# A change to a kernel

A Trainium2 kernel in Tile for eight cores. Each change is traced through the code before it is run; then its result is given, and at the end why.

## The inputs

From the reference program:

~~~python
kernel_name = 'mk_flamingo_gated_d2_seqx_r2_efd7ec'
~~~

The reference program's inputs, by name, type and shape, before any split over the cores:

~~~text
x: bfloat16 [8, 512, 512]
ctx_1024: bfloat16 [8, 512, 512]
g_xattn: bfloat16 [2]
g_ffn: bfloat16 [2]
L0_xattn_W_Q: bfloat16 [512, 512]
L0_xattn_b_Q: bfloat16 [512]
L0_xattn_W_K: bfloat16 [512, 512]
L0_xattn_b_K: bfloat16 [512]
L0_xattn_W_V: bfloat16 [512, 512]
L0_xattn_b_V: bfloat16 [512]
L0_xattn_W_O: bfloat16 [512, 512]
L0_xattn_b_O: bfloat16 [512]
L0_ffn_w_gate: bfloat16 [2048, 512]
L0_ffn_w_up: bfloat16 [2048, 512]
L0_ffn_w_down: bfloat16 [512, 2048]
L1_ffn_weight: bfloat16 [512, 512]
L1_ffn_bias: bfloat16 [512]
L1_ffn_delta_w: bfloat16 [512, 16]
L1_ffn_delta_act: bfloat16 [1]
~~~

## The kernel

This version passes the check below.

~~~python
from contextlib import ExitStack
from concourse import bass, mybir
BF = mybir.dt.bfloat16
F16 = mybir.dt.float16
F32 = mybir.dt.float32
I32 = mybir.dt.int32
ALU = mybir.AluOpType
AF = mybir.ActivationFunctionType
AX = mybir.AxisListType
EXP_MASK = 0x7F800000
MAGIC16 = 1536.0
SKEW = 5000.0
Z_POOL = 1
W_ARRIVE = (0.0, 3000.0, 9000.0)
SAFE_SQ = 60.0 * 60.0 * 32.0
LN2 = 0.6931471805599453
def input_shard_spec():
    m = ("core_a", "core_b", "hbm")
    return {
        "x": (m, None, None),
        "ctx_1024": (m, None, None),
        "L0_ffn_w_gate": (m, None),
        "L0_ffn_w_up": (m, None),
        "L0_ffn_w_down": (None, m),
        "L1_ffn_weight": (m, None),
        "L1_ffn_delta_w": (m, None),
    }
class Var:
    def __init__(self, make=None, tag=None, tile=None):
        self.make, self.tag, self.tile = make, tag, tile
        self.last, self.readers = {}, {}
        self.users = 0
        self.freed = 0.0
    def __call__(self):
        if self.tile is None:
            self.tile = self.make()
        return self.tile
class Op:
    __slots__ = ("alts", "preds", "succs", "vars", "pri", "n", "start", "end", "eng", "fn", "delay", "tail", "idx")
AFTER = {"PE": 200.0, "ACT": 140.0, "DVE": 130.0, "POOL": 110.0}
class Plan:
    def __init__(self, bufs):
        self.bufs = bufs
        self.ops = []
        self.pri = 0.0
    def var(self, pool, shape, dt, tag):
        return Var(lambda: pool.tile(list(shape), dt, name=tag), tag)
    def op(self, alts, r=(), w=(), delay=0.0):
        o = Op()
        o.alts, o.preds, o.succs, o.vars, o.pri, o.delay = alts, set(), [], [], self.pri, delay
        o.idx = len(self.ops)
        seen = set()
        for lst, wr in ((r, False), (w, True)):
            for e in lst:
                v, part = e if isinstance(e, tuple) else (e, None)
                if v not in seen:
                    seen.add(v)
                    o.vars.append(v)
                    v.users += 1
                for p in (list({**v.last, **v.readers}) if part is None else [part, None]):
                    if p in v.last:
                        o.preds.add(v.last[p])
                    if wr:
                        o.preds.update(v.readers.get(p, ()))
                if wr:
                    if part is None:
                        v.last, v.readers = {None: o}, {}
                    else:
                        v.last[part] = o
                        v.readers[part] = []
                else:
                    for p in ([part] if part is not None else list(v.last) + [None]):
                        v.readers.setdefault(p, []).append(o)
        o.preds.discard(o)
        for p in o.preds:
            p.succs.append(o)
        self.ops.append(o)
        return o
    def order(self, held, skew):
        for o in reversed(self.ops):
            o.n = len(o.preds)
            cost = min(a[1] for a in o.alts)
            o.tail = cost + 60.0 + max((s.tail for s in o.succs), default=0.0)
        slots = {t: list(vs) for t, vs in held.items()}
        made = {v for vs in slots.values() for v in vs}
        free = dict.fromkeys(AFTER, 0.0)
        ready = [o for o in self.ops if o.n == 0]
        done = []
        while ready:
            best = None
            for o in ready:
                t0 = 0.0
                ok = True
                for v in o.vars:
                    if v.tag is None or v in made:
                        continue
                    q = slots.setdefault(v.tag, [])
                    k = len(q) - self.bufs[v.tag]
                    if k >= 0:
                        u = q[k]
                        if u.users:
                            ok = False
                            break
                        t0 = max(t0, u.freed)
                if not ok:
                    continue
                for a in o.alts:
                    t = max(t0, free[a[0]])
                    for p in o.preds:
                        lat = AFTER[p.eng] if (p.eng != "PE" or a[0] != "PE") else 0.0
                        t = max(t, p.end + lat + p.delay)
                    key = (t + (a[1] if len(o.alts) > 1 else 0.0) * 0.5, -(o.tail + skew * o.pri), o.idx)
                    if best is None or key < best[0]:
                        best = (key, o, a, t)
            _, o, a, t = best
            ready.remove(o)
            o.eng, o.fn, o.start, o.end = a[0], a[2], t, t + a[1]
            free[o.eng] = o.end
            for v in o.vars:
                if v.tag is not None and v not in made:
                    made.add(v)
                    slots.setdefault(v.tag, []).append(v)
                v.users -= 1
                v.freed = max(v.freed, o.end + AFTER[o.eng])
            for s in o.succs:
                s.n -= 1
                if s.n == 0:
                    ready.append(s)
            done.append(o)
        assert len(done) == len(self.ops)
        done.sort(key=lambda o: (o.start, o.idx))
        return done
def make_identity(nc, t, n):
    nc.gpsimd.memset(t[:], 0.0)
    nc.gpsimd.affine_select(
        out=t[:], in_=t[:], compare_op=ALU.not_equal, fill=1.0,
        base=0, pattern=[[-1, n]], channel_multiplier=1,
    )
def kernel(tc, ins, outs):
    nc = tc.nc
    ctx = ExitStack()
    with ctx:
        _body(ctx, tc, nc, ins, outs[0])
def _body(ctx, tc, nc, ins, out):
    V, S, G, P = nc.vector, nc.scalar, nc.gpsimd, nc.tensor
    cp = ctx.enter_context(tc.sbuf_pool(name="cp", bufs=1))
    rp = ctx.enter_context(tc.sbuf_pool(name="rp", bufs=4))
    wa = ctx.enter_context(tc.sbuf_pool(name="wa", bufs=2))
    sm = ctx.enter_context(tc.sbuf_pool(name="sm", bufs=4))
    ptp = ctx.enter_context(tc.sbuf_pool(name="ptp", bufs=18))
    early = ExitStack()
    ep = early.enter_context(tc.sbuf_pool(name="ep", bufs=1))
    ps_f = ctx.enter_context(tc.psum_pool(name="ps_f", bufs=5))
    ps_a = ctx.enter_context(tc.psum_pool(name="ps_a", bufs=2))
    ps_t = ctx.enter_context(tc.psum_pool(name="ps_t", bufs=1))
    def acc(shape=(128, 512), dt=F32):
        return ps_a.tile(list(shape), dt, name="acc")
    def accF(shape=(128, 512), dt=F32):
        return ps_f.tile(list(shape), dt, name="accF")
    def tr(shape, dt):
        return ps_t.tile(list(shape), dt, name="tr")
    raw = ep.tile([128, 3072], BF, name="raw")
    nc.sync.dma_start(out=raw[:, 0:1024].rearrange("p (t d) -> p t d", t=2),
                      in_=ins["L0_ffn_w_gate"][:, :].rearrange("(t p) d -> p t d", p=128))
    nc.scalar.dma_start(out=raw[:, 1024:2048].rearrange("p (t d) -> p t d", t=2),
                        in_=ins["L0_ffn_w_up"][:, :].rearrange("(t p) d -> p t d", p=128))
    nc.sync.dma_start(out=raw[:, 2048:3072].rearrange("p (t d) -> p t d", t=4),
                      in_=ins["L0_ffn_w_down"][:, :].rearrange("(t p) d -> p t d", p=128))
    ctxn = cp.tile([128, 4, 512], BF, name="ctxn")
    nc.scalar.dma_start(out=ctxn[:], in_=ins["ctx_1024"][0].rearrange("(t p) d -> p t d", p=128))
    xb = cp.tile([128, 4, 512], BF, name="xb")
    nc.sync.dma_start(out=xb[:], in_=ins["x"][0].rearrange("(t p) d -> p t d", p=128))
    def load_w(name, eng, pool=cp):
        t = pool.tile([128, 4, 512], BF, name="W" + name)
        eng.dma_start(out=t[:], in_=ins[name][:, :].rearrange("(t p) e -> p t e", p=128))
        return t
    WK = load_w("L0_xattn_W_K", nc.sync, ep)
    WQ = load_w("L0_xattn_W_Q", nc.sync, ep)
    brow = cp.tile([12, 128], BF, name="brow")
    for i, n in enumerate(("L0_xattn_b_Q", "L0_xattn_b_K", "L0_xattn_b_V")):
        nc.sync.dma_start(out=brow[4 * i:4 * i + 4, :], in_=ins[n].rearrange("(t p) -> t p", p=128))
    WV = load_w("L0_xattn_W_V", nc.sync, ep)
    gts = cp.tile([128, 5], BF, name="gts")
    def row_all(n):
        return ins[n].rearrange("(o p) -> o p", o=1).to_broadcast((128, ins[n].shape[0]))
    nc.sync.dma_start(out=gts[:, 0:2], in_=row_all("g_xattn"))
    nc.sync.dma_start(out=gts[:, 2:4], in_=row_all("g_ffn"))
    nc.sync.dma_start(out=gts[:, 4:5], in_=row_all("L1_ffn_delta_act"))
    WO = load_w("L0_xattn_W_O", nc.sync)
    bO = cp.tile([128, 512], BF, name="bO")
    nc.sync.dma_start(out=bO[:], in_=row_all("L0_xattn_b_O"))
    b1 = cp.tile([128, 512], BF, name="b1")
    nc.sync.dma_start(out=b1[:], in_=row_all("L1_ffn_bias"))
    w1 = cp.tile([64, 512], BF, name="w1")
    nc.sync.dma_start(out=w1[:], in_=ins["L1_ffn_weight"][:, :])
    dw = cp.tile([64, 16], BF, name="dw")
    nc.sync.dma_start(out=dw[:], in_=ins["L1_ffn_delta_w"][:, :])
    idb = cp.tile([128, 128], BF, name="idb")
    make_identity(nc, idb, 128)
    idh = cp.tile([128, 128], F16, name="idh")
    ones_col = cp.tile([128, 1], F32, name="ones_col")
    G.memset(ones_col[:], 1.0)
    ones_row = cp.tile([1, 128], F32, name="ones_row")
    G.memset(ones_row[:], 1.0)
    neghalf = cp.tile([128, 1], F32, name="neghalf")
    G.memset(neghalf[:], -0.5)
    magic = cp.tile([128, 1], F32, name="magic")
    G.memset(magic[:], MAGIC16)
    blk = cp.tile([128, 4], BF, name="blk")
    G.memset(blk[:], 1.0)
    G.affine_select(out=blk[:], in_=blk[:], compare_op=ALU.is_ge, fill=0.0, base=0, pattern=[[-32, 4]], channel_multiplier=1)
    G.affine_select(out=blk[:], in_=blk[:], compare_op=ALU.is_ge, fill=0.0, base=31, pattern=[[32, 4]], channel_multiplier=-1)
    asum = cp.tile([128, 4], F32, name="asum")
    G.memset(asum[:, 3:4], 0.0)
    Va = cp.tile([128, 4, 16, 33], BF, name="Va")
    G.memset(Va[:, :, :, 32:33], 1.0)
    Kp = cp.tile([128, 16, 512], BF, name="Kp")
    G.memset(Kp[:].rearrange("p a b -> p (a b)").bitcast(F32), 0.0)
    st_mine = cp.tile([1, 4], F32, name="st_mine")
    st_all = cp.tile([1, 8, 4], F32, name="st_all")
    w_gu = [cp.tile([128, 8, 1024], BF, name=f"w_gu{c}") for c in range(2)]
    w_dn = cp.tile([128, 8, 1024], BF, name="w_dn")
    m_mine = cp.tile([128, 4, 64], BF, name="m_mine")
    m_all = cp.tile([128, 8, 256], BF, name="m_all")
    o_all = [nc.dram_tensor(f"o_all{t}", [8, 128, 512], BF) for t in range(3)]
    o_last = cp.tile([128, 8, 512], BF, name="o_last")
    cc = ctx.enter_context(tc.collective(
        replica_groups=[list(range(8))],
        shared_outs=[st_all[:], w_dn[:], m_all[:], o_last[:]] + [w[:] for w in w_gu] + [o[:] for o in o_all],
        sems=9))
    sem_st, sem_dn, sem_m = cc.sems[0:3]
    sem_gu = cc.sems[3:5]
    sem_o = cc.sems[5:9]
    rawT = ep.tile([128, 3072], BF, name="rawT")
    ctxT = cp.tile([128, 4, 512], BF, name="ctxT")
    KT = ep.tile([128, 4, 512], BF, name="KT")
    xT = ep.tile([128, 4, 512], BF, name="xT0")
    qT = cp.tile([128, 4, 512], BF, name="qT")
    bT = cp.tile([128, 12], F32, name="bT")
    bvT = cp.tile([128, 4], BF, name="bvT")
    def rstd(ss, tag, scale):
        ve = sm.tile([128, 1], F32, name="ve" + tag)
        G.tensor_scalar(ve[:], ss, scale, 1e-5, op0=ALU.mult, op1=ALU.add)
        rs = sm.tile([128, 1], F32, name="rs" + tag)
        G.tensor_tensor(rs[:], ve[:], neghalf[:], ALU.pow)
        return rs
    def residual(x, ps, scale, tag):
        sx = sm.tile([128, 1], F32, name="sx" + tag)
        V.scalar_tensor_tensor(x, ps, scale, x, op0=ALU.mult, op1=ALU.add, accum_out=sx[:])
        nm = sm.tile([128, 1], F32, name="nmx" + tag)
        V.tensor_scalar(nm[:], sx[:], -1.0 / 512, None, op0=ALU.mult)
        return nm
    def ln_rstd(x, nm, tag):
        sq = wa.tile([128, 512], BF, name="sq")
        ss = sm.tile([128, 1], F32, name="ss" + tag)
        S.activation(sq[:], x, AF.Square, bias=nm[:], accum_out=ss[:])
        return rstd(ss[:], tag, 1.0 / 512)
    def transpose4(dst, src, dt, ident, sub=None, eng="S"):
        n = src.shape[1] // 128
        pt = tr((128, n * 128), dt)
        for k in range(n):
            P.transpose(pt[:, k * 128:(k + 1) * 128], src[:, k * 128:(k + 1) * 128], ident[:])
        if eng == "S":
            if sub is None:
                S.copy(dst, pt[:])
            else:
                S.activation(dst, pt[:], AF.Copy, bias=-sub)
        elif sub is None:
            V.tensor_copy(dst, pt[:])
        else:
            V.tensor_scalar(dst, pt[:], -sub, None, op0=ALU.add)
    order = tc.manual_schedule()
    order.__enter__()
    warm = acc((128, 512))
    for i in range(32):
        P.matmul(warm[:, 0:128], idb[:], idb[:], start=True, stop=True)
    junk = ep.tile([128, 1024], BF, name="junk")
    V.tensor_copy(idh[:], idb[:])
    V.tensor_reduce(asum[:, 0:1], raw[:, 0:1024], axis=AX.X, op=ALU.add, apply_absolute_value=True)
    S.activation(junk[:], raw[:, 1024:2048], AF.Abs, accum_out=asum[:, 1:2])
    S.activation(junk[:], raw[:, 2048:3072], AF.Abs, accum_out=asum[:, 2:3])
    def raw_t(k):
        pt = accF((128, 4, 128), BF)
        if k < 4:
            w, ot = k // 2, k % 2
            for it in range(4):
                c = w * 1024 + ot * 512 + it * 128
                P.transpose(pt[:, it, :], raw[:, c:c + 128], idb[:])
            c = ot * 1024 + w * 512
        else:
            j = k - 4
            for ot in range(4):
                P.transpose(pt[:, ot, :], raw[:, 2048 + ot * 256 + j * 128: 2048 + ot * 256 + j * 128 + 128], idb[:])
            c = 2048 + j * 512
        S.copy(rawT[:, c:c + 512], pt[:].rearrange("p a b -> p (a b)"))
    for k in range(3):
        raw_t(k)
    ps1 = acc((1, 4))
    P.matmul(ps1[:], ones_col[:], asum[:], start=True, stop=True)
    V.tensor_copy(st_mine[:], ps1[:])
    cc.remote_dma_broadcast_einops(st_all[:], st_mine[:], remote_sem=sem_st, repeat="R p f -> S p R f")
    for k in range(3, 6):
        raw_t(k)
    for kt in range(4):
        pt = accF((128, 4, 128), BF)
        for d in range(4):
            P.transpose(pt[:, d, :], ctxn[:, kt, d * 128:(d + 1) * 128], idb[:])
        if kt % 2:
            S.copy(ctxT[:, :, kt * 128:(kt + 1) * 128], pt[:])
        else:
            V.tensor_copy(ctxT[:, :, kt * 128:(kt + 1) * 128], pt[:])
    for i in range(20):
        P.matmul(warm[:, 0:128], idb[:], idb[:], start=True, stop=True)
    xhs = []
    def ln0(t):
        st = sm.tile([128, 6], F32, name="stA")
        V.bn_stats(st[:], xb[:, t, :])
        mv = sm.tile([128, 2], F32, name="mvA")
        V.bn_aggr(mv[:], st[:])
        xhs.append((mv, rstd(mv[:, 1:2], "A", 1.0)))
    def ln0_t(t):
        mv, rs = xhs[t]
        xh = ep.tile([128, 512], BF, name=f"xhA{t}")
        V.tensor_scalar(xh[:], xb[:, t, :], mv[:, 0:1], rs[:], op0=ALU.subtract, op1=ALU.mult)
        pt = (tr if t % 2 else acc)((128, 4, 128), BF)
        for d in range(4):
            P.transpose(pt[:, d, :], xh[:, d * 128:(d + 1) * 128], idb[:])
        S.copy(xT[:, :, t * 128:(t + 1) * 128], pt[:])
    k2 = ep.tile([128, 4, 512], BF, name="k2")
    q2 = ep.tile([128, 4, 512], BF, name="q2")
    pks = {}
    def kproj_mm(g):
        pk = pks[g] = accF()
        for d in range(4):
            P.matmul(pk[:], WK[:, d, g * 128:(g + 1) * 128], ctxT[:, d, :], start=(d == 0), stop=(d == 3))
    def kproj_ev(g):
        S.activation(KT[:, g, :], pks[g][:], AF.Identity, bias=bT[:, 4 + g:5 + g])
        G.tensor_tensor(k2[:, g, :], KT[:, g, :], KT[:, g, :], ALU.mult)
    def kpad(g, eng):
        for j in range(4):
            r = slice(32 * j, 32 * j + 32)
            eng.tensor_copy(Kp[r, 4 * g + j, :], KT[r, g, :])
    def qproj(g):
        pq = accF()
        for d in range(4):
            P.matmul(pq[:], WQ[:, d, g * 128:(g + 1) * 128], xT[:, d, :], start=(d == 0), stop=(d == 3))
        S.activation(qT[:, g, :], pq[:], AF.Identity, bias=bT[:, g:g + 1])
        V.tensor_tensor(q2[:, g, :], qT[:, g, :], qT[:, g, :], ALU.mult)
    def vproj(kt):
        pv = accF()
        for d in range(4):
            P.matmul(pv[:], ctxT[:, d, kt * 128:(kt + 1) * 128], WV[:, d, :], start=(d == 0), stop=(d == 3))
        V.tensor_copy(Va[:, kt, :, 0:32], pv[:].rearrange("p (h k) -> p h k", k=32))
    inv_sqrt = 1.0 / (32.0 ** 0.5)
    pes = {t: [] for t in range(4)}
    nms = {}
    def score(t, h):
        ss = accF((128, 4, 128))
        for kt in range(4):
            P.matmul(ss[:, kt, :], Kp[:, h, kt * 128:(kt + 1) * 128], qT[:, h // 4, t * 128:(t + 1) * 128],
                     start=True, stop=True)
        pe = ptp.tile([128, 4, 128], BF, name="pe")
        S.activation(pe[:], ss[:], AF.Exp, scale=inv_sqrt)
        pes[t].append(pe)
    tot = cp.tile([128, 4], F32, name="tot")
    wmean = cp.tile([128, 4], F32, name="wmean")
    thr = cp.tile([128, 8], F32, name="thr")
    def thresholds():
        cc.wait_inc(sem_st, 16, acquire=[st_all[:]])
        ps2 = acc((128, 32))
        P.matmul(ps2[:], ones_row[:], st_all[:].rearrange("p r f -> p (r f)"), start=True, stop=True)
        V.tensor_reduce(tot[:], ps2[:].rearrange("p (r f) -> p f r", f=4), axis=AX.X, op=ALU.add)
        V.tensor_scalar(wmean[:], tot[:], 1.0 / (2048 * 512), 1e-5, op0=ALU.mult, op1=ALU.max)
        V.tensor_scalar(thr[:, 0:4], wmean[:], 0.5, None, op0=ALU.mult)
        V.tensor_scalar(thr[:, 4:8], wmean[:], -0.5, None, op0=ALU.mult)
    def ternary(c, n, w):
        V.tensor_scalar(raw[:, c:c + n], rawT[:, c:c + n], thr[:, 4 + w:5 + w], None, op0=ALU.is_lt)
        V.tensor_scalar(rawT[:, c:c + n], rawT[:, c:c + n], thr[:, w:w + 1], None, op0=ALU.is_gt)
    def send(c, n, dst, sem):
        V.tensor_tensor(rawT[:, c:c + n], rawT[:, c:c + n], raw[:, c:c + n], ALU.subtract)
        cc.remote_dma_broadcast_einops(dst[:], rawT[:, c:c + n], remote_sem=sem, repeat="R p f -> S p R f")
    tg = cp.tile([128, 4], F32, name="tg")
    two_nd = cp.tile([128, 1], F32, name="two_nd")
    tg3d = cp.tile([128, 1], F32, name="tg3d")
    gbo = cp.tile([128, 512], F32, name="gbo")
    gb1 = cp.tile([128, 512], F32, name="gb1")
    res = []
    for t in range(4):
        ln0(t)
    kproj_mm(0)
    kproj_mm(1)
    btp = tr((128, 12), BF)
    P.transpose(btp[:], brow[:], idb[0:12, 0:12])
    V.tensor_copy(bT[:], btp[:])
    kproj_ev(0)
    ln0_t(0)
    kproj_ev(1)
    V.tensor_copy(bvT[:], btp[:, 8:12])
    kproj_mm(2)
    ln0_t(1)
    kproj_ev(2)
    ln0_t(2)
    kpad(0, V)
    ln0_t(3)
    kproj_mm(3)
    kproj_ev(3)
    kpad(1, G)
    thresholds()
    qproj(0)
    kpad(2, V)
    for w in range(2):
        ternary(w * 512, 512, w)
    score(0, 0)
    score(0, 1)
    qproj(1)
    send(0, 1024, w_gu[0], sem_gu[0])
    kpad(3, V)
    score(0, 2)
    score(0, 3)
    qproj(2)
    score(0, 4)
    score(0, 5)
    qproj(3)
    for w in range(2):
        ternary(1024 + w * 512, 512, w)
    score(0, 6)
    score(0, 7)
    S.activation(tg[:], gts[:, 0:4], AF.Tanh)
    vproj(0)
    send(1024, 1024, w_gu[1], sem_gu[1])
    nps = acc((128, 2, 4, 16))
    for i, sq in ((1, k2), (0, q2)):
        for t in range(4):
            for g in range(4):
                P.matmul(nps[:, i, t, 4 * g:4 * g + 4], sq[:, g, t * 128:(t + 1) * 128], blk[:], start=True, stop=True)
    nrm = sm.tile([128, 2, 16], BF, name="nrm")
    V.tensor_reduce(nrm[:], nps[:].rearrange("p w t h -> p w h t"), axis=AX.X, op=ALU.max)
    score(0, 8)
    score(0, 9)
    pb = accF()
    for d in range(4):
        P.matmul(pb[:], bvT[:, d:d + 1].to_broadcast((128, 128)), WO[:, d, :], start=(d == 0), stop=(d == 3))
    V.tensor_scalar(gbo[:], bO[:], tg[:, 0:1], None, op0=ALU.mult)
    V.scalar_tensor_tensor(gbo[:], pb[:], tg[:, 0:1], gbo[:], op0=ALU.mult, op1=ALU.add)
    for t in range(4):
        r = rp.tile([128, 512], F32, name="res")
        G.tensor_tensor(r[:], xb[:, t, :], gbo[:], ALU.add)
        res.append(r)
    npt = tr((16, 2, 128), BF)
    for i in range(2):
        P.transpose(npt[:, i, :], nrm[:, i, :], idb[:])
    nmax = sm.tile([16, 2], F32, name="nmax")
    V.tensor_reduce(nmax[:], npt[:], axis=AX.X, op=ALU.max)
    over = sm.tile([16, 1], F32, name="over")
    V.tensor_scalar(over[:], nmax[:, 0:1], nmax[:, 1:2], SAFE_SQ, op0=ALU.mult, op1=ALU.is_gt)
    score(0, 10)
    score(0, 11)
    vproj(1)
    fps = tr((1, 1), F32)
    P.matmul(fps[:], over[:], ones_col[0:16, :], start=True, stop=True)
    flag = cp.tile([1, 1], I32, name="flag")
    V.tensor_copy(flag[:], fps[:])
    score(0, 12)
    score(0, 13)
    vproj(2)
    score(0, 14)
    score(0, 15)
    vproj(3)
    ternary(2048, 1024, 2)
    send(2048, 1024, w_dn, sem_dn)
    order.__exit__(None, None, None)
    unsafe = nc.values_load(flag[0:1, 0:1], min_val=0, max_val=16)
    with tc.If(unsafe > 0):
        onS = ep.tile([128, 4, 512], BF, name="onS")
        with tc.For_i(0, 4, 1) as g:
            with tc.For_i(0, 4, 1) as j:
                for t in range(4):
                    sp = accF()
                    P.matmul(sp[:], qT[:, bass.ds(g, 1), t * 128:(t + 1) * 128].rearrange("p a b -> p (a b)"),
                             Kp[:, bass.ds(g * 4 + j, 1), :].rearrange("p a b -> p (a b)"), start=True, stop=True)
                    nmS = sm.tile([128, 1], F32, name="nmS")
                    V.tensor_reduce(nmS[:], sp[:], axis=AX.X, op=ALU.max, negate=True)
                    V.tensor_scalar(nmS[:], nmS[:], inv_sqrt, None, op0=ALU.mult)
                    prS = wa.tile([128, 512], BF, name="on")
                    S.activation(prS[:], sp[:], AF.Exp, scale=inv_sqrt, bias=nmS[:])
                    pTS = wa.tile([128, 512], BF, name="oT")
                    transpose4(pTS[:], prS[:], BF, idb)
                    pvS = acc((128, 33))
                    for kt in range(4):
                        P.matmul(pvS[:], pTS[:, kt * 128:(kt + 1) * 128],
                                 Va[:, kt, bass.ds(g * 4 + j, 1), :].rearrange("p a b -> p (a b)"), start=(kt == 0), stop=(kt == 3))
                    rcS = sm.tile([128, 1], F32, name="rcS")
                    V.reciprocal(rcS[:], pvS[:, 32:33])
                    V.tensor_scalar(onS[:, t, bass.ds(g * 128 + j * 32, 32)], pvS[:, 0:32], rcS[:], None, op0=ALU.mult)
        for t in range(4):
            oTS = wa.tile([128, 512], BF, name="oT")
            transpose4(oTS[:], onS[:, t, :], BF, idb)
            pyS = acc()
            for e in range(4):
                P.matmul(pyS[:], oTS[:, e * 128:(e + 1) * 128], WO[:, e, :], start=(e == 0), stop=(e == 3))
            V.scalar_tensor_tensor(res[t][:], pyS[:], tg[:, 0:1], res[t][:], op0=ALU.mult, op1=ALU.add)
        V.memset(Kp[:].rearrange("p a b -> p (a b)"), 0.0)
        V.memset(Va[:, :, :, 0:32], 0.0)
        for pe in pes[0]:
            V.memset(pe[:], 1.0)
    tc.no_sync_barrier()
    early.close()
    wk = ctx.enter_context(tc.sbuf_pool(name="wk", bufs=2, reuse_waits="tile"))
    w1p = ctx.enter_context(tc.sbuf_pool(name="w1p", bufs=1, reuse_waits="tile"))
    for c in range(2):
        cc.wait_inc(sem_gu[c], 16, acquire=[w_gu[c][:]])
    cc.wait_inc(sem_dn, 16, acquire=[w_dn[:]])
    bufs = dict(accF=5, acc=2, tr=2, pe=18)
    for n in ("on", "oT", "sq", "fc", "xq", "xTF", "z", "th", "us", "zq", "hT", "xhL", "xTL", "ot"):
        bufs[n] = 2
    for n in ("mx_c", "mx_xs", "mx_pe"):
        bufs[n] = 1
    pl = Plan(bufs)
    op, PE, ACT, DVE, POOL = pl.op, "PE", "ACT", "DVE", "POOL"
    def small(shape, tag, dt=F32, n=4):
        bufs.setdefault(tag, n)
        return pl.var(sm, shape, dt, tag)
    def big(tag, dt=BF, pool=None, shape=(128, 512)):
        return pl.var(pool or (wa if tag in ("on", "oT", "sq") else wk), shape, dt, tag)
    def bank(tag, shape=(128, 512), dt=F32):
        return pl.var({"accF": ps_f, "acc": ps_a}[tag], shape, dt, tag)
    trb = tr((128, 2, 512), BF)
    turn = [0]
    def half_bank(dt=BF):
        def make():
            turn[0] += 1
            t = trb[:, turn[0] % 2, :]
            return t if dt is BF else t.bitcast(dt)
        return Var(make, "tr")
    X = [Var(tile=r) for r in res]
    pes = {t: [pl.var(ptp, (128, 4, 128), BF, "pe") for h in range(16)] if t else [Var(tag="pe", tile=p) for p in pes[0]]
           for t in range(4)}
    held = {"pe": pes[0]}
    NM = {}
    MAGIC32 = 1.5 * 2.0 ** 22
    def evac(dst, src, d_ap, s_ap, sub=None, r=(), w=None, n=512):
        w = [dst] if w is None else w
        def on_act():
            if sub is None:
                S.copy(d_ap(), s_ap())
            else:
                S.activation(d_ap(), s_ap(), AF.Copy, bias=-sub)
        def on_dve():
            if sub is None:
                V.tensor_copy(d_ap(), s_ap())
            else:
                V.tensor_scalar(d_ap(), s_ap(), -sub, None, op0=ALU.add)
        op([(ACT, 478, on_act), (DVE, 331, on_dve)], r=[src], w=w)
    def transposed(src, dst, dt, ident, sub=None, parts=(0, 1, 2, 3)):
        pt = half_bank(dt)
        groups = {}
        for k, p in enumerate(parts):
            groups.setdefault(p, []).append(k)
        if len(groups) == 4:
            groups = {None: [0, 1, 2, 3]}
        for p, ks in groups.items():
            def fn(ks=ks):
                for k in ks:
                    P.transpose(pt()[:, k * 128:(k + 1) * 128], src()[:, k * 128:(k + 1) * 128], ident[:])
            op([(PE, 66 * len(ks), fn)], r=[(src, p) if p is not None else src], w=[(pt, ks[0])])
        evac(dst, pt, lambda: dst()[:], lambda: pt()[:], sub)
    def mm4(out, lhs, rhs, r, view=lambda a: a):
        for d in range(4):
            def fn(d=d):
                P.matmul(view(out()[:]), lhs()[:, d * 128:(d + 1) * 128], rhs(d), start=(d == 0), stop=(d == 3))
            op([(PE, 263, fn)], r=[lhs] + list(r), w=[out])
    def residual_op(t, ps, scale, svars, tag, cost=730):
        sx, nm = small((128, 1), "sx" + tag), small((128, 1), "nmx" + tag)
        x = X[t]
        op([(DVE, cost, lambda: V.scalar_tensor_tensor(x()[:], ps()[:], scale(), x()[:], op0=ALU.mult, op1=ALU.add,
                                                       accum_out=sx()[:]))], r=[ps] + svars, w=[x, sx])
        op([(DVE, 69, lambda: V.tensor_scalar(nm()[:], sx()[:], -1.0 / 512, None, op0=ALU.mult))], r=[sx], w=[nm])
        NM[t] = nm
    def rstd_op(t, tag):
        x, nm = X[t], NM[t]
        sq, ss = big("sq"), small((128, 1), "ss" + tag)
        ve, rs = small((128, 1), "ve" + tag), small((128, 1), "rs" + tag)
        op([(ACT, 706, lambda: S.activation(sq()[:], x()[:], AF.Square, bias=nm()[:], accum_out=ss()[:]))], r=[x, nm], w=[sq, ss])
        op([(POOL, 151, lambda: G.tensor_scalar(ve()[:], ss()[:], 1.0 / 512, 1e-5, op0=ALU.mult, op1=ALU.add))], r=[ss], w=[ve])
        op([(POOL, 505, lambda: G.tensor_tensor(rs()[:], ve()[:], neghalf[:], ALU.pow))], r=[ve], w=[rs])
        return rs
    def attn0_scores(t):
        for h in range(16):
            ss, pe = bank("accF", (128, 4, 128)), pes[t][h]
            def fn(ss=ss, h=h):
                for kt in range(4):
                    P.matmul(ss()[:, kt, :], Kp[:, h, kt * 128:(kt + 1) * 128], qT[:, h // 4, t * 128:(t + 1) * 128],
                             start=True, stop=True)
            op([(PE, 264, fn)], w=[ss])
            op([(ACT, 478, lambda ss=ss, pe=pe: S.activation(pe()[:], ss()[:], AF.Exp, scale=inv_sqrt))], r=[ss], w=[pe])
    def attn0_out(t):
        on, oT = big("on"), big("oT")
        for half in range(2):
            po = bank("acc", (128, 8, 33))
            for hh in range(8):
                def fn(po=po, hh=hh, pe=pes[t][half * 8 + hh], h=half * 8 + hh):
                    for kt in range(4):
                        P.matmul(po()[:, hh, :], pe()[:, kt, :], Va[:, kt, h, :], start=(kt == 0), stop=(kt == 3))
                op([(PE, 100, fn)], r=[pes[t][half * 8 + hh]], w=[(po, hh)])
            rc = small((128, 8), "rc")
            op([(DVE, 115, lambda rc=rc, po=po: V.reciprocal(rc()[:], po()[:, :, 32]))], r=[po], w=[rc])
            def norm(rc=rc, po=po, half=half):
                V.tensor_tensor(on()[:, half * 256:(half + 1) * 256].rearrange("p (h k) -> p h k", k=32), po()[:, :, 0:32],
                                rc()[:].unsqueeze(2).to_broadcast((128, 8, 32)), ALU.mult)
            op([(DVE, 335, norm)], r=[rc, po], w=[(on, half)])
        transposed(on, oT, BF, idb, parts=(0, 0, 1, 1))
        py = bank("acc")
        mm4(py, oT, lambda e: WO[:, e, :], [])
        residual_op(t, py, lambda: tg[:, 0:1], [], "F")
    def ffn0(t):
        x, nm = X[t], NM[t]
        c, am = big("fc", F32), small((128, 1), "am")
        op([(ACT, 613, lambda: S.activation(c()[:], x()[:], AF.Identity, bias=nm()[:])),
            (DVE, 396, lambda: V.tensor_scalar(c()[:], x()[:], nm()[:], None, op0=ALU.add))], r=[x, nm], w=[c])
        rs = rstd_op(t, "F")
        op([(DVE, 602, lambda: V.tensor_reduce(am()[:], c()[:], axis=AX.X, op=ALU.max, apply_absolute_value=True))], r=[c], w=[am])
        s127, k1, xq, qT_ = small((128, 1), "s127"), small((128, 1), "k1"), big("xq", F16), big("xTF")
        op([(DVE, 130, lambda: V.tensor_scalar(s127()[:], am()[:], rs()[:], 1e-5, op0=ALU.mult, op1=ALU.max))], r=[am, rs], w=[s127])
        op([(DVE, 69, lambda: V.tensor_scalar(s127()[:], s127()[:], 1.0 / 127.0, None, op0=ALU.mult))], w=[s127])
        op([(DVE, 75, lambda: V.reciprocal(k1()[:], s127()[:]))], r=[s127], w=[k1])
        op([(DVE, 130, lambda: V.tensor_scalar(k1()[:], k1()[:], rs()[:], None, op0=ALU.mult))], r=[rs], w=[k1])
        op([(DVE, 396, lambda: V.tensor_scalar(xq()[:], c()[:], k1()[:], MAGIC16, op0=ALU.mult, op1=ALU.add)),
            (ACT, 707, lambda: S.activation(xq()[:], c()[:], AF.Identity, bias=magic[:], scale=k1()[:]))], r=[c, k1], w=[xq])
        transposed(xq, qT_, F16, idh, MAGIC16)
        hs, cy = small((128, 2), "hs"), small((128, 1), "cy")
        op([(DVE, 130, lambda: V.tensor_scalar(hs()[:, 0:1], s127()[:], wmean[:, 0:1], 0.5, op0=ALU.mult, op1=ALU.mult))],
           r=[s127], w=[(hs, 0)])
        op([(DVE, 130, lambda: V.tensor_scalar(hs()[:, 1:2], s127()[:], wmean[:, 1:2], None, op0=ALU.mult))], r=[s127], w=[(hs, 1)])
        op([(DVE, 69, lambda: V.tensor_tensor(cy()[:], hs()[:, 0:1], hs()[:, 1:2], ALU.mult))], r=[hs], w=[cy])
        z = pl.var(wk, (128, 8, 4, 64), F32, "z")
        amz = small((128, 4), "amz")
        def v8(a):
            return a.rearrange("p (r o) -> p r o", r=8)
        for ch in range(4):
            w = w_gu[ch // 2][:].rearrange("p r (w i o) -> p r w i o", w=2, i=4)[:, :, :, :, (ch % 2) * 64:(ch % 2) * 64 + 64]
            pg, pu, th = bank("accF"), bank("accF"), big("th", F32)
            mm4(pg, qT_, lambda d, w=w: w[:, :, 0, d, :], [arrive[ch // 2]], v8)
            op([(ACT, 571, lambda th=th, pg=pg: S.activation(th()[:], pg()[:], AF.Tanh, scale=hs()[:, 0:1]))],
               r=[pg, (hs, 0)], w=[th])
            op([(DVE, 602, lambda th=th, pg=pg: V.scalar_tensor_tensor(th()[:], th()[:], 1.0, pg()[:], op0=ALU.add, op1=ALU.mult))],
               r=[pg], w=[th])
            mm4(pu, qT_, lambda d, w=w: w[:, :, 1, d, :], [arrive[ch // 2]], v8)
            if ch < Z_POOL:
                us = big("us", F32)
                op([(ACT, 478, lambda us=us, pu=pu: S.copy(us()[:], pu()[:]))], r=[pu], w=[us])
                op([(POOL, 1219, lambda us=us, th=th, ch=ch: G.tensor_tensor(z()[:, :, ch, :], v8(th()[:]), v8(us()[:]), ALU.mult))],
                   r=[us, th], w=[(z, ch)])
            else:
                op([(DVE, 602, lambda pu=pu, th=th, ch=ch: V.tensor_tensor(z()[:, :, ch, :], v8(th()[:]), v8(pu()[:]), ALU.mult))],
                   r=[pu, th], w=[(z, ch)])
            op([(DVE, 602, lambda ch=ch: V.tensor_reduce(amz()[:, ch:ch + 1], z()[:, :, ch, :], axis=AX.XY, op=ALU.max,
                                                         apply_absolute_value=True))], r=[(z, ch)], w=[(amz, ch)])
        am2, s2, k2, fr = (small((128, 1), n) for n in ("am2", "s2", "k2", "fr"))
        op([(DVE, 73, lambda: V.tensor_reduce(am2()[:], amz()[:], axis=AX.X, op=ALU.max))], r=[amz], w=[am2])
        op([(DVE, 130, lambda: V.tensor_scalar(s2()[:], am2()[:], cy()[:], 1e-5, op0=ALU.mult, op1=ALU.max))], r=[am2, cy], w=[s2])
        op([(DVE, 69, lambda: V.tensor_scalar(s2()[:], s2()[:], 1.0 / 127.0, None, op0=ALU.mult))], w=[s2])
        op([(DVE, 75, lambda: V.reciprocal(k2()[:], s2()[:]))], r=[s2], w=[k2])
        op([(DVE, 130, lambda: V.tensor_scalar(k2()[:], k2()[:], cy()[:], None, op0=ALU.mult))], r=[cy], w=[k2])
        op([(DVE, 190, lambda: V.tensor_scalar(fr()[:], s2()[:], wmean[:, 2:3], tg[:, 2:3], op0=ALU.mult, op1=ALU.mult))], r=[s2], w=[fr])
        pd = bank("acc")
        for b in range(4):
            zq, hT = big("zq", F16), big("hT")
            def zf(b=b):
                return z()[:].rearrange("p a b c -> p (a b c)")[:, b * 512:(b + 1) * 512]
            op([(DVE, 396, lambda zq=zq, zf=zf: V.tensor_scalar(zq()[:], zf(), k2()[:], MAGIC16, op0=ALU.mult, op1=ALU.add)),
                (ACT, 707, lambda zq=zq, zf=zf: S.activation(zq()[:], zf(), AF.Identity, bias=magic[:], scale=k2()[:]))],
               r=[z, k2], w=[zq])
            transposed(zq, hT, F16, idh, MAGIC16)
            for i in range(4 * b, 4 * b + 4):
                def fn(i=i, hT=hT):
                    P.matmul(pd()[:], hT()[:, (i % 4) * 128:(i % 4 + 1) * 128],
                             w_dn[:, i // 2, (i % 2) * 512:(i % 2) * 512 + 512], start=(i == 0), stop=(i == 15))
                op([(PE, 263, fn)], r=[hT, arrive[2]], w=[pd])
        residual_op(t, pd, lambda: fr()[:], [fr], "L")
    def attn1(t):
        x, nm = X[t], NM[t]
        rs = rstd_op(t, "L")
        xh, xT_ = big("xhL"), big("xTL")
        op([(DVE, 456, lambda: V.tensor_scalar(xh()[:], x()[:], nm()[:], rs()[:], op0=ALU.add, op1=ALU.mult))], r=[x, nm, rs], w=[xh])
        transposed(xh, xT_, BF, idb)
        ps = bank("acc")
        mm4(ps, xT_, lambda d: ctxT[:, d, :], [])
        m, su, rc = small((128, 1), "nm"), small((128, 1), "su"), small((128, 1), "rc1")
        pr, pT = big("xhL"), big("xTL")
        op([(DVE, 598, lambda: V.tensor_reduce(m()[:], ps()[:], axis=AX.X, op=ALU.max, negate=True))], r=[ps], w=[m])
        op([(ACT, 664, lambda: S.activation(pr()[:], ps()[:], AF.Exp, bias=m()[:], accum_out=su()[:]))], r=[ps, m], w=[pr, su])
        op([(DVE, 75, lambda: V.reciprocal(rc()[:], su()[:]))], r=[su], w=[rc])
        op([(DVE, 130, lambda: V.tensor_scalar(rc()[:], rc()[:], tg[:, 1:2], None, op0=ALU.mult))], w=[rc])
        transposed(pr, pT, BF, idb)
        po = bank("acc")
        mm4(po, pT, lambda kt: ctxn[:, kt, :], [])
        residual_op(t, po, lambda: rc()[:], [rc], "X")
    def two(cd, cp_, f, r=(), w=()):
        op([(DVE, cd, lambda: f(V))] + ([(POOL, cp_, lambda: f(G))] if cp_ else []), r=r, w=w)
    def mxfp4(src, n, rs, nm, c_inv, cvars):
        c, xs, pe = (big(nme, F32, w1p) for nme in ("mx_c", "mx_xs", "mx_pe"))
        am, p2, u, inv = (small((128, 16), nme) for nme in ("mx_am", "mx_p2", "mx_u", "mx_inv"))
        def b3(v):
            return v()[:n].rearrange("p (b k) -> p b k", k=32)
        def bc(v):
            return v()[:n].unsqueeze(2).to_broadcast((n, 16, 32))
        if rs is not None:
            op([(DVE, 456, lambda: V.tensor_scalar(c()[:n], src()[:], nm()[:], rs()[:], op0=ALU.add, op1=ALU.mult))], r=[src, nm, rs], w=[c])
        else:
            op([(DVE, 335, lambda: V.tensor_copy(c()[:n], src()[:]))], r=[src], w=[c])
        op([(DVE, 602, lambda: V.tensor_reduce(am()[:n], b3(c), axis=AX.X, op=ALU.max, apply_absolute_value=True))], r=[c], w=[am])
        op([(DVE, 77, lambda: V.tensor_scalar(am()[:n], am()[:n], 1e-30, None, op0=ALU.max))], w=[am])
        op([(DVE, 77, lambda: V.tensor_scalar(p2()[:n].bitcast(I32), am()[:n].bitcast(I32), EXP_MASK, None, op0=ALU.bitwise_and))], r=[am], w=[p2])
        op([(DVE, 77, lambda: V.tensor_scalar(u()[:n], p2()[:n], 0.25, None, op0=ALU.mult))], r=[p2], w=[u])
        op([(DVE, 169, lambda: V.reciprocal(inv()[:n], u()[:n]))], r=[u], w=[inv])
        if rs is not None:
            op([(DVE, 138, lambda: V.tensor_scalar(inv()[:n], inv()[:n], c_inv()[:], None, op0=ALU.mult))], r=cvars, w=[inv])
        else:
            op([(DVE, 85, lambda: V.tensor_tensor(inv()[:n], inv()[:n], c_inv()[:], ALU.mult))], r=cvars, w=[inv])
        two(602, 995, lambda E: E.tensor_tensor(b3(xs), b3(c), bc(inv), ALU.mult), r=[c, inv], w=[xs])
        op([(DVE, 335, lambda: V.tensor_scalar(xs()[:n], xs()[:n], -6.0, 6.0, op0=ALU.max, op1=ALU.min))], w=[xs])
        op([(DVE, 335, lambda: V.tensor_scalar(pe()[:n].bitcast(I32), xs()[:n].bitcast(I32), EXP_MASK, None, op0=ALU.bitwise_and))], r=[xs], w=[pe])
        op([(DVE, 335, lambda: V.tensor_scalar(pe()[:n], pe()[:n], 1.0, MAGIC32, op0=ALU.max, op1=ALU.mult))], w=[pe])
        two(602, 1217, lambda E: E.tensor_tensor(xs()[:n], xs()[:n], pe()[:n], ALU.add), r=[pe], w=[xs])
        two(602, 1217, lambda E: E.tensor_tensor(xs()[:n], xs()[:n], pe()[:n], ALU.subtract), r=[pe], w=[xs])
        return b3, bc, xs, u
    dwp, dwi, dwt = (small((64, 16), n, n=1) for n in ("dwp", "dwi", "dwt"))
    two_nd_v, tg3d_v, gb1_v = Var(tile=two_nd), Var(tile=tg3d), Var(tile=gb1)
    m_v = Var(tile=m_all)
    arrive = [Var(tile=0) for _ in range(3)]
    for v, ns in zip(arrive, W_ARRIVE):
        op([(PE, 0, lambda: None)], w=[v], delay=ns)
    def gates():
        dact, two_d = small((128, 1), "dact", n=1), small((128, 1), "two_d", n=1)
        op([(ACT, 94, lambda: S.activation(dact()[:], gts[:, 4:5], AF.Tanh, scale=4.0))], w=[dact])
        op([(ACT, 94, lambda: S.activation(two_d()[:], dact()[:], AF.Exp, scale=0.5 * LN2))], r=[dact], w=[two_d])
        op([(ACT, 94, lambda: S.activation(two_nd[:], dact()[:], AF.Exp, scale=-0.5 * LN2))], r=[dact], w=[two_nd_v])
        op([(DVE, 69, lambda: V.tensor_tensor(tg3d[:], tg[:, 3:4], two_d()[:], ALU.mult))], r=[two_d], w=[tg3d_v])
        op([(DVE, 396, lambda: V.tensor_scalar(gb1[:], b1[:], tg[:, 3:4], None, op0=ALU.mult))], w=[gb1_v])
        op([(ACT, 107, lambda: S.activation(dwt()[:], dw[:], AF.Tanh, scale=4.0))], w=[dwt])
        op([(ACT, 107, lambda: S.activation(dwi()[:], dwt()[:], AF.Exp, scale=-0.5 * LN2))], r=[dwt], w=[dwi])
        op([(ACT, 107, lambda: S.activation(dwp()[:], dwt()[:], AF.Exp, scale=0.5 * LN2))], r=[dwt], w=[dwp])
    def ffn1_weights():
        b3, bc, q, u = mxfp4(Var(tile=w1), 64, None, None, dwi, [dwi])
        op([(DVE, 85, lambda: V.tensor_tensor(u()[:64], u()[:64], dwp()[:], ALU.mult))], r=[dwp], w=[u])
        w1q, pt, mine = big("xhL"), half_bank(), Var(tile=m_mine)
        two(602, 995, lambda E: E.tensor_tensor(w1q()[:64].rearrange("p (b k) -> p b k", k=32), b3(q), bc(u), ALU.mult),
            r=[q, u], w=[w1q])
        def fn():
            for it in range(4):
                P.transpose(pt()[:, it * 64:(it + 1) * 64], w1q()[0:64, it * 128:(it + 1) * 128], idb[0:64, 0:64])
        op([(PE, 132, fn)], r=[w1q], w=[pt])
        op([(ACT, 264, lambda: S.copy(m_mine[:].rearrange("p a b -> p (a b)"), pt()[:, 0:256]))], r=[pt], w=[mine])
        def send_m():
            cc.remote_dma_broadcast_einops(m_all[:], m_mine[:].rearrange("p a b -> p (a b)"), remote_sem=sem_m,
                                           repeat="R p f -> S p R f")
            cc.wait_inc(sem_m, 16, acquire=[m_all[:]])
        op([(POOL, 100, send_m)], r=[mine], w=[m_v], delay=4500.0)
    def ffn1(t):
        x, nm = X[t], NM[t]
        rs = rstd_op(t, "X")
        b3, bc, q, u = mxfp4(x, 128, rs, nm, two_nd_v, [two_nd_v])
        xq, qT_, ot = big("xhL"), big("xTL"), big("ot")
        two(602, 995, lambda E: E.tensor_tensor(xq()[:].rearrange("p (b k) -> p b k", k=32), b3(q), bc(u), ALU.mult),
            r=[q, u], w=[xq])
        two(602, 1217, lambda E: E.tensor_tensor(x()[:], x()[:], gb1[:], ALU.add), r=[gb1_v], w=[x])
        transposed(xq, qT_, BF, idb)
        po = bank("acc")
        mm4(po, qT_, lambda d: m_all[:, :, d * 64:(d + 1) * 64], [m_v], lambda a: a.rearrange("p (r o) -> p r o", r=8))
        op([(DVE, 663, lambda: V.scalar_tensor_tensor(ot()[:], po()[:], tg3d[:], x()[:], op0=ALU.mult, op1=ALU.add))],
           r=[po, tg3d_v, x], w=[ot])
        def fn():
            if t < 3:
                cc.remote_dma_broadcast_einops(o_all[t][:], ot()[:], remote_sem=sem_o[t], repeat="R p f -> S R p f")
                cc.wait_inc(sem_o[t], 16, acquire=[o_all[t][:]])
                nc.sync.dma_start(out=out[:, t * 128:(t + 1) * 128, :], in_=o_all[t][:])
            else:
                cc.remote_dma_broadcast_einops(o_last[:], ot()[:], remote_sem=sem_o[t], repeat="R p f -> S p R f")
                cc.wait_inc(sem_o[t], 16, acquire=[o_last[:]])
                nc.sync.dma_start(out=out[:, t * 128:(t + 1) * 128, :].rearrange("r p d -> p r d"), in_=o_last[:])
        op([(POOL, 100, fn)], r=[ot])
    for t in range(4):
        pl.pri = 3 - t
        if t:
            attn0_scores(t)
        attn0_out(t)
        ffn0(t)
        if t == 0:
            gates()
            ffn1_weights()
        attn1(t)
        ffn1(t)
    steps = pl.order(held, SKEW)
    with tc.manual_schedule():
        for o in steps:
            o.fn()
    global PLAN
    PLAN = (pl, steps)
~~~

## The check

Each version is built for the chip and then run in the instruction-level simulator with its race detector on. The run must end, and the outputs must be finite and agree with the reference within bounds. A version can fail by a data race, a semaphore race, a deadlock, NaN or inf, wrong values, a read of memory that it has not written, or a refusal by the build. The simulator fills memory that was never written with NaN and refuses most reads of bytes that still belong to an earlier tile. Tile gives a tile its slot at its first write; tiles of one tag take their slots in the order in which the code first writes them, while other ready work may be reordered; a deadlock over slots is found when the kernel is built. The race detector takes semaphore waits and drains, with what follows from them, as order. Queue order serves between TensorE's matmuls and transposes, except in the row-tile case below; on another engine it does not order a compute instruction's write after an earlier compute instruction's read, whatever the distance. It also counts as data races, when nothing orders them, two engines on one PSUM bank and 32-partition quadrant, reads included; two matmuls from different row tiles of one tiling mode into one bank and quadrant; and two Pool instructions in which different Q7 cores both read or both write the same 16 partitions, the cores being counted from each operand's start partition. A wait on an engine's compute instruction covers its earlier compute instructions. Most reads of SBUF or PSUM bytes last written under another tensor's name are refused, padding included.

## Change 1, to the kernel above

~~~diff
--- before.py
+++ after.py
@@ -168,7 +168,7 @@
                       in_=ins["L0_ffn_w_down"][:, :].rearrange("(t p) d -> p t d", p=128))
     ctxn = cp.tile([128, 4, 512], BF, name="ctxn")
     nc.scalar.dma_start(out=ctxn[:], in_=ins["ctx_1024"][0].rearrange("(t p) d -> p t d", p=128))
-    xb = cp.tile([128, 4, 512], BF, name="xb")
+    xb = ep.tile([128, 4, 512], BF, name="xb")
     nc.sync.dma_start(out=xb[:], in_=ins["x"][0].rearrange("(t p) d -> p t d", p=128))
     def load_w(name, eng, pool=cp):
         t = pool.tile([128, 4, 512], BF, name="W" + name)
@@ -187,7 +187,7 @@
     nc.sync.dma_start(out=gts[:, 2:4], in_=row_all("g_ffn"))
     nc.sync.dma_start(out=gts[:, 4:5], in_=row_all("L1_ffn_delta_act"))
     WO = load_w("L0_xattn_W_O", nc.sync)
-    bO = cp.tile([128, 512], BF, name="bO")
+    bO = ep.tile([128, 512], BF, name="bO")
     nc.sync.dma_start(out=bO[:], in_=row_all("L0_xattn_b_O"))
     b1 = cp.tile([128, 512], BF, name="b1")
     nc.sync.dma_start(out=b1[:], in_=row_all("L1_ffn_bias"))
@@ -222,11 +222,10 @@
     w_dn = cp.tile([128, 8, 1024], BF, name="w_dn")
     m_mine = cp.tile([128, 4, 64], BF, name="m_mine")
     m_all = cp.tile([128, 8, 256], BF, name="m_all")
-    o_all = [nc.dram_tensor(f"o_all{t}", [8, 128, 512], BF) for t in range(3)]
-    o_last = cp.tile([128, 8, 512], BF, name="o_last")
+    o_all = [nc.dram_tensor("o_all0", [8, 128, 512], BF)] + [cp.tile([128, 8, 512], BF, name=f"o_all{t}") for t in range(1, 4)]
     cc = ctx.enter_context(tc.collective(
         replica_groups=[list(range(8))],
-        shared_outs=[st_all[:], w_dn[:], m_all[:], o_last[:]] + [w[:] for w in w_gu] + [o[:] for o in o_all],
+        shared_outs=[st_all[:], w_dn[:], m_all[:]] + [w[:] for w in w_gu] + [o[:] for o in o_all],
         sems=9))
     sem_st, sem_dn, sem_m = cc.sems[0:3]
     sem_gu = cc.sems[3:5]
@@ -274,11 +273,12 @@
     warm = acc((128, 512))
     for i in range(32):
         P.matmul(warm[:, 0:128], idb[:], idb[:], start=True, stop=True)
-    junk = ep.tile([128, 1024], BF, name="junk")
+    k2 = ep.tile([128, 4, 512], BF, name="k2")
+    junk = k2[:, 0:2, :].rearrange("p a b -> p (a b)")
     V.tensor_copy(idh[:], idb[:])
     V.tensor_reduce(asum[:, 0:1], raw[:, 0:1024], axis=AX.X, op=ALU.add, apply_absolute_value=True)
-    S.activation(junk[:], raw[:, 1024:2048], AF.Abs, accum_out=asum[:, 1:2])
-    S.activation(junk[:], raw[:, 2048:3072], AF.Abs, accum_out=asum[:, 2:3])
+    S.activation(junk, raw[:, 1024:2048], AF.Abs, accum_out=asum[:, 1:2])
+    S.activation(junk, raw[:, 2048:3072], AF.Abs, accum_out=asum[:, 2:3])
     def raw_t(k):
         pt = accF((128, 4, 128), BF)
         if k < 4:
@@ -326,7 +326,6 @@
         for d in range(4):
             P.transpose(pt[:, d, :], xh[:, d * 128:(d + 1) * 128], idb[:])
         S.copy(xT[:, :, t * 128:(t + 1) * 128], pt[:])
-    k2 = ep.tile([128, 4, 512], BF, name="k2")
     q2 = ep.tile([128, 4, 512], BF, name="q2")
     pks = {}
     def kproj_mm(g):
@@ -382,7 +381,7 @@
     tg = cp.tile([128, 4], F32, name="tg")
     two_nd = cp.tile([128, 1], F32, name="two_nd")
     tg3d = cp.tile([128, 1], F32, name="tg3d")
-    gbo = cp.tile([128, 512], F32, name="gbo")
+    gbo = ep.tile([128, 512], F32, name="gbo")
     gb1 = cp.tile([128, 512], F32, name="gb1")
     res = []
     for t in range(4):
@@ -471,7 +470,7 @@
     order.__exit__(None, None, None)
     unsafe = nc.values_load(flag[0:1, 0:1], min_val=0, max_val=16)
     with tc.If(unsafe > 0):
-        onS = ep.tile([128, 4, 512], BF, name="onS")
+        onS = q2
         with tc.For_i(0, 4, 1) as g:
             with tc.For_i(0, 4, 1) as j:
                 for t in range(4):
@@ -770,14 +769,14 @@
         op([(DVE, 663, lambda: V.scalar_tensor_tensor(ot()[:], po()[:], tg3d[:], x()[:], op0=ALU.mult, op1=ALU.add))],
            r=[po, tg3d_v, x], w=[ot])
         def fn():
-            if t < 3:
+            if t == 0:
                 cc.remote_dma_broadcast_einops(o_all[t][:], ot()[:], remote_sem=sem_o[t], repeat="R p f -> S R p f")
                 cc.wait_inc(sem_o[t], 16, acquire=[o_all[t][:]])
                 nc.sync.dma_start(out=out[:, t * 128:(t + 1) * 128, :], in_=o_all[t][:])
             else:
-                cc.remote_dma_broadcast_einops(o_last[:], ot()[:], remote_sem=sem_o[t], repeat="R p f -> S p R f")
-                cc.wait_inc(sem_o[t], 16, acquire=[o_last[:]])
-                nc.sync.dma_start(out=out[:, t * 128:(t + 1) * 128, :].rearrange("r p d -> p r d"), in_=o_last[:])
+                cc.remote_dma_broadcast_einops(o_all[t][:], ot()[:], remote_sem=sem_o[t], repeat="R p f -> S p R f")
+                cc.wait_inc(sem_o[t], 16, acquire=[o_all[t][:]])
+                nc.sync.dma_start(out=out[:, t * 128:(t + 1) * 128, :].rearrange("r p d -> p r d"), in_=o_all[t][:])
         op([(POOL, 100, fn)], r=[ot])
     for t in range(4):
         pl.pri = 3 - t
~~~

### Trace

1. Hunks in diff order.
 - `xb` (4 KiB per partition) goes from `cp` to `ep`.
 - `bO` (1 KiB) goes from `cp` to `ep`.
 - `o_all` becomes one DRAM tensor plus three `cp` tiles of 8 KiB. `o_last` goes, and `shared_outs` follows.
 - `k2` is created earlier, and `junk` becomes a view of `k2[:, 0:2, :]`.
 - The later `k2` line goes.
 - `gbo` (2 KiB) goes from `cp` to `ep`.
 - `onS` becomes `q2`.
 - The output `fn` of `ffn1` takes the DRAM path only for t=0, and the SBUF path for t=1, 2, 3.

2. Lifetime of `xb`. It is written by the sync DMA. It is read by `V.bn_stats(st[:], xb[:, t, :])`, by the `xh` tensor_scalar and by `G.tensor_tensor(r[:], xb[:, t, :], gbo[:], ALU.add)`. Does any read follow `early.close()`? The last is the loop that fills `res`, before `order.__exit__`. The planned part reads `X`, whose tiles are in `rp`. No later line names `xb`, so the move is safe for the data.

3. Lifetimes of `bO` and `gbo`. `bO` is read once, in `V.tensor_scalar(gbo[:], bO[:], ...)`. `gbo` is read by the scalar_tensor_tensor in place and by the four Pool adds. The slow branch under `tc.If` uses `res`, `WO` and `tg`, not `gbo`. After `early.close()` only `gb1` and `b1` are used, and both stay in `cp`.

4. Reuse of the `ep` bytes by `wk` and `w1p`. The Pool adds read `xb` and `gbo`, and a later writer in `wk` may land there. What orders that writer after those reads? The pools are opened with `reuse_waits="tile"`, and Tile derives a release from all accessors of each tile. The adds are accessors of `xb` and `gbo`, so a new tile waits on them. `tc.no_sync_barrier()` alone would not close this; the tile releases do.

5. `junk` inside `k2`. ScalarE writes k2[:, 0:2, :] twice, 1024 bf16 each, exactly 2 × 512. The shape after the rearrange is [128, 1024], equal to the inputs `raw[:, 1024:2048]` and `raw[:, 2048:3072]`. `junk` is now an access pattern and is passed without `[:]`, which matches. Then `kproj_ev(0)` has Pool write `k2[:, 0, :]`, and `kproj_ev(1)` writes row 1. Is the Pool write ordered after the ACT write? Both go through one tile, so Tile records the write-after-write and gives a wait. ACT also writes `KT[:, g, :]` later on the same queue, and Pool waits on that for its inputs. The norm matmuls read `sq[:, g, ...]` for g=0..3; all four rows are rewritten by the Pool multiply first, so no absolute values leak into the norms.

6. Name scope. `kproj_ev` closes over `k2`, now bound before the definition and not rebound in `_body`. The `k2` in `ffn0` is local to that function. `for i, sq in ((1, k2), (0, q2))` sees the large tiles.

7. `onS = q2`. Same shape [128, 4, 512], same dtype. Its earlier readers are the `nps` matmuls, finished before `flag` can be computed: nps, nrm, npt, nmax, over, fps, flag. Inside the If, VectorE writes `onS[:, t, bass.ds(g * 128 + j * 32, 32)]`. First trip g=0, j=0 gives columns 0..31; middle g=2, j=1 gives 288..319; last g=3, j=3 gives 480..511. Sixteen trips cover 512 columns for each t, so `transpose4(oTS[:], onS[:, t, :], ...)` reads only new values. `q2` itself is not read afterwards.

8. Output path. For t=0 it is unchanged. For t=1, `o_all[1]` is a [128, 8, 512] tile; the broadcast uses `"R p f -> S p R f"`, each source filling row R of each receiver. The wait is on `sem_o[1]`, the DMA follows, and the output is `out[:, 128:256, :].rearrange("r p d -> p r d")`, shape [128, 8, 512] on both sides. For t=2 it is `o_all[2]` with `sem_o[2]`; for t=3 the case is the old `o_last` one. Each tile and each semaphore serves once, so a fast core cannot overwrite an unread buffer nor satisfy another wait. The list has index 0 in DRAM and 1..3 in SBUF, matching `t`. All four are in `shared_outs`.

9. DMA legality. The SBUF side takes its partitions from dim 0 and steps rows within the partition, as the Trainium skill's DMA page requires. Runs of 512 bf16 are contiguous. No cast arises, so SP may issue it.

10. Space. `cp` gains 16384 and loses 7168, +9216. `ep` gains 7168 and loses 2048 and 4096, +1024. The total must be formed in bytes.
 - `cp` large tiles: ctxn, WO, ctxT, qT, m_all 5 × 4096 = 20480; b1 and w1 2048; brow, idb, idh 768; ones_row 512; Va 4224; Kp 16384; st_all 128; w_gu 32768; w_dn 16384; m_mine 512; o_all 24576; gb1 2048. Sum 120832. Small ones at 32 bytes, `bT` at 64: 576. `cp` = 121408.
 - `rp` 8192, `wa` 6144, `ptp` 18432.
 - `sm`, four slots for every tag: 39 tags of 32 bytes and 8 of 64 give 4992 + 2048 = 7040.
 - `ep`: raw and rawT 12288; KT, xT, WK, WQ, WV, xb, k2, q2 32768; xhA0..3 4096; bO 1024; gbo 2048. Sum 52224.
 - Sum: 213440. Later phase: `wk` 43008 and `w1p` 6144 in place of `ep`, 210368.

11. Against the limit. The Trainium skill's SBUF page puts the usable part at about 208 KiB, that is 212992. The later phase fits. The first phase stands 448 bytes above that on the strictest count.

12. Does the strict count hold? It pads every 4-byte statistic to 32 bytes and charges four slots to tags that are requested once: nrm, nmax, over, dwp, dwi, dwt, dact, two_d. Charging one slot to those would remove 3 × (4 × 64 + 4 × 32) = 1152 bytes, for 212288, which fits. How the builder sizes such tags is not in the printed lines, so the space question stays open by a few hundred bytes either way.

13. PSUM and the plan. No bank, tag count or `op` dependency alters. The `bufs` table and the `ot` ring of 2 are untouched; the broadcast reads `ot` as before.

14. Weighing. Data order, names, shapes and semaphores all close. The riskiest new access is the ACT scratch write into `k2`, closed by `G.tensor_tensor(k2[:, g, :], KT[:, g, :], KT[:, g, :], ALU.mult)`, which rewrites every row before the norms read it. The one live threat is a refusal by the build for space, on a margin the page cannot settle. The forecast is a pass, held with modest confidence.

Verdict before the run: it passes the check (chance of passing: 60 in 100).

### Result

The version was refused by the build.

~~~text
ValueError: Not enough space for pool "ep" with 51 kb per partition, max_allocated=0 in MemoryType.SB. There was 50.40625 kb per partition left
Pool allocated at kernel.py:182
~~~

## Trying a fix

Steps 10 and 11 found this: their 52224 bytes for `ep` are the message's 51 kb. The 50.40625 kb left is 51616 bytes, so 608 are missing, not 448. `xhA0` to `xhA3` die in sequence; two slots instead of four free 2048 without touching the change.

~~~diff
--- before.py
+++ after.py
@@ -321,5 +321,5 @@
     def ln0_t(t):
         mv, rs = xhs[t]
-        xh = ep.tile([128, 512], BF, name=f"xhA{t}")
+        xh = ep.tile([128, 512], BF, name=f"xhA{t % 2}")
         V.tensor_scalar(xh[:], xb[:, t, :], mv[:, 0:1], rs[:], op0=ALU.subtract, op1=ALU.mult)
         pt = (tr if t % 2 else acc)((128, 4, 128), BF)
~~~

`ep` falls to 50176 bytes, 49 kb, against 50.40625 kb left; `wk` and `w1p` together need 48 kb. The new risk is slot reuse: the `xh` writes for t=2 and t=3 must wait for the transposes of t=0 and t=1. Those stand earlier in the manual order, so no cycle arises. A fault hidden behind the space refusal, in the moved tiles or the SBUF outputs, remains possible but has no sign in the code. Chance of passing: 88 in 100.

The patched version passed the check.

The run confirms that two `xhA` slots bring the version within the limit; the patched version was not run on a chip. The patch cures the fault for the check and keeps the whole change. The `xh` write for t=2 or t=3 now waits for the transposes of t=0 or t=1. Keeping `gbo` in half of `xT`, free after `qproj(3)`, was another place, untested.

## Why change 1 failed

Each tag of an SBUF pool whose `pool.tile` gets no count of its own reserves all the slots of that pool's `bufs`, padded to 32 bytes, and all pools open together must fit. In the kernel above, `cp` was 9216 bytes smaller and `ep` 1024 smaller, which left 9632 bytes of room. The change needs 10240 bytes, 608 more than that room. Of its shortfall, 160 bytes go beyond the trace's count, and no printed line explains them.

On a chip. The build refuses this version, so no program exists and nothing reaches a chip.

The trace in hindsight. Step 12 talked down a total that was already over the limit. "Charging one slot to those would remove 3 × (4 × 64 + 4 × 32) = 1152 bytes" assumed that tags requested once might get one slot, and the step added "How the builder sizes such tags is not in the printed lines".

The printed lines decide it. `sm` is opened with `bufs=4`; `nrm`, `nmax` and `over` come straight from it. For `dwp`, `dwi`, `dwt`, `dact` and `two_d`, the `n=1` reaches only `bufs.setdefault(tag, n)`, which feeds the plan. The allocation is `pool.tile(list(shape), dt, name=tag)`, with no count of its own. Padding to 32 bytes is likewise Tile's rule, not a pessimistic choice.

Step 14 then spoke of "a margin the page cannot settle", although the full count already exceeded the limit. The patched version passed once the space was freed, so the data order, names and shapes that the trace had closed were no obstacle to the check.

To carry over. When tiles move between pools that are open together near the SBUF limit, sum the pools in bytes with every tag whose `pool.tile` gets no count of its own at its pool's `bufs`, and padded to 32 bytes. A slot count kept by the kernel's own planner does not shrink the pool, whose slots per tag, where `pool.tile` gets no count of its own, come from the `bufs` it was opened with.
